# A change to a kernel

A Trainium2 kernel in raw Bass. Each change is traced through the code before it is run; then its result is given, and at the end why.

## The inputs

The reference program's inputs, by name, type and shape:

~~~text
x: float32 [4, 256, 256]
ctx_512: float32 [4, 256, 64]
L0_attn_cos: float32 [512, 16]
L0_attn_sin: float32 [512, 16]
L0_attn_Wq: float32 [256, 256]
L0_attn_Wk: float32 [256, 256]
L0_attn_Wv: float32 [256, 256]
L0_attn_Wo: float32 [256, 256]
L0_xattn_W0: float32 [8, 64, 32]
L0_xattn_a_self0: float32 [8, 32]
L0_xattn_a_neigh0: float32 [8, 32]
L0_xattn_b0: float32 [8, 32]
L0_xattn_W1: float32 [8, 256, 32]
L0_xattn_a_self1: float32 [8, 32]
L0_xattn_a_neigh1: float32 [8, 32]
L0_xattn_b1: float32 [8, 32]
L0_ffn_w1: float32 [682, 256]
L0_ffn_w3: float32 [682, 256]
L0_ffn_w2: float32 [256, 682]
L1_attn_Wq: float32 [256, 256]
L1_attn_Wk: float32 [256, 256]
L1_attn_Wv: float32 [256, 256]
L1_attn_Wo: float32 [256, 256]
L1_xattn_Wq: float32 [2048, 256]
L1_xattn_w_kc_q: float32 [16, 128, 192]
L1_xattn_w_kc_kv: float32 [16, 128, 64]
L1_xattn_W_qr: float32 [16, 192, 64]
L1_xattn_W_kr: float32 [16, 64, 64]
L1_xattn_Wo: float32 [256, 2048]
L1_ffn_gate_kernel: float32 [256, 8]
L1_ffn_wi_0: float32 [8, 256, 256]
L1_ffn_wi_1: float32 [8, 256, 256]
L1_ffn_wo: float32 [8, 256, 256]
~~~

## The kernel

This version passes the check below. Parts that the changes do not touch are left out, as marked.

~~~python
from contextlib import ExitStack
import numpy as np
import concourse.bass as bass
from concourse import mybir
F32 = mybir.dt.float32
F32R = mybir.dt.float32r
BF16 = mybir.dt.bfloat16
U32 = mybir.dt.uint32
ALU = mybir.AluOpType
ACT = mybir.ActivationFunctionType
AX = mybir.AxisListType
P = 128
B, S, D = 4, 256, 256
NPAIR = 2
TILES = B * S // P
TPP = TILES // NPAIR
PT = TPP * P
CTX = 64
GH, GO = 8, 32
HID = 682
HC = 6
HP = HC * P
# ... lines 23 to 27 left out
GN = 2 * NPAIR * GH * 2
# ... lines 29 to 35 left out
def build_decoder(nc, x, x_t, ctx_rows, ctx_t, wa, gat_w0, gat_w1, gat_a, gat_b, ffn1, ffn3, ffn2,
# ... lines 37 to 39 left out
    with ctx:
        def sb(name, shape, dt=F32):
            return ctx.enter_context(nc.sbuf_tensor(name, shape, dt))
        def sem(name):
            return ctx.enter_context(nc.semaphore(name))
# ... lines 45 to 50 left out
        def carve(region, at, *dims, rows=P):
            n = int(np.prod(dims))
            v = region[0:rows, at:at + n]
            if len(dims) == 2:
                v = v.rearrange("p (a b) -> p a b", a=dims[0])
            elif len(dims) == 3:
                v = v.rearrange("p (a b c) -> p a b c", a=dims[0], b=dims[1])
            return v
        X = sb("X", [P, TILES, D])
# ... lines 60 to 65 left out
        ident = sb("ident", [P, P])
# ... lines 67 to 82 left out
        ternary, E1 = over(("ternary", 2 * 2 * HP + HC * D, F32R), ("E1", 8 * PT))
        w1t, w3t = carve(ternary, 0, 2, HP), carve(ternary, 2 * HP, 2, HP)
        w2t = carve(ternary, 4 * HP, HC, D)
        ctx_lat_t = carve(E1, 0, 8, PT)
        abs_sum = sb("abs_sum", [P, 3])
        half_scale = sb("half_scale", [P, 3])
        neg_half = sb("neg_half", [P, 3])
        full_scale = sb("full_scale", [P, 3])
        out_scale = sb("out_scale", [P, 1])
        MW = sb("MW", [P, 6144])
        mq, mkcq = carve(MW, 0, 8, D), carve(MW, 2048, 2, 8, P, rows=QCH)
        mqr, mkr = carve(MW, 4096, 8, MCQ, rows=MR), carve(MW, 5632, 8, MR, rows=MR)
        raw = [carve(MW, a, b) for a, b in ((0, 2 * HP), (2 * HP, 2 * HP), (4 * HP, HC * D))]
        mkckv, mo = carve(MW, 0, MH, CTX), carve(MW, 1024, MH, D)
# ... lines 97 to 115 left out
        A1, RA, RF = over(("A1", 12416), ("RA", 4096 + 2 * HC * PT, F32R), ("RF", 10240, F32R))
        R1, = over(("R1", 1024, F32R))
        ft = [carve(A1, 1024 * i, TPP, D) for i in range(2)]
        mask = [carve(A1, 2048 + 1024 * i, TPP, D) for i in range(2)]
        sneg = [carve(A1, 4096 + 32 * i, TPP, GH) for i in range(2)]
        tneg, a2, nl = carve(A1, 4160, 2, 512), carve(A1, 5184, 2, 512), carve(A1, 6208, 2, 512)
        eb, pb, ptb = carve(A1, 7232, 2, 512), carve(A1, 8256, 3, 512), carve(A1, 9792, 2, 512)
# ... lines 123 to 129 stand in the diff
        a_den = carve(A1, 11856, TPP, 2, 8)
        a_bc = carve(A1, 0, 4, D)
        vp, t1, t2 = carve(A1, 0, TPP, 512), carve(A1, 2048, 512), carve(A1, 2560, 512)
        roped, rp = carve(A1, 3072, 2, 512), carve(A1, 4096, 2, 2048)
        pd, ns_d = carve(A1, 8192, 4, 384), carve(A1, 9728, 3, 384)
        qkt, atd, ptd = carve(RD, 0, 16, PT), carve(E1, 0, 4, PT), carve(E1, 2048, 2, 384)
        nmin_d, sum_d = sb("nmin_d", [P, 4, 2]), sb("sum_d", [P, 4, 2])
# ... lines 137 to 140 left out
        logits, top8, top_i = (carve(A1, 10240 + 64 * i, TILES, NE) for i in range(3))
        top_f = carve(A1, 10432, TILES, 8)
        gap, w_first, w_second = (carve(A1, 10496 + 8 * i, TILES) for i in range(3))
        pick1, pick2, combine = (carve(A1, 10520 + 64 * i, TILES, NE) for i in range(3))
        fold_g, fold_b = carve(A0, 0, 2, 512, rows=QCH), carve(A0, 1024, 512)
        kv_cos, kv_sin = carve(A0, 2048, TILES, CTX), carve(A0, 2560, TILES, CTX)
        bank = [ctx.enter_context(nc.psum_tensor(f"bank{i}", [P, 512], F32)) for i in range(8)]
        names = ("xt0 xt1 x wa ident block wg0 wg1 ga gb ctxt ctxr sel tri rope mrope iota ffn1 ffn3 ffn2 "
                 "wd fold_r0 fold_b0 fold_q0 fold_r1 fold_b1 fold_q1 fold2 gate").split()
        ld = {n: sem("ld_" + n) for n in names}
        slot_ld = [sem(f"ld_slot{i}") for i in range(4)]
        stored = sem("stored")
        consts_ready, casts_ready = sem("consts"), sem("casts")
        pool_link, dve_link = sem("pool_link"), sem("dve_link")
        y_ready, r_done, stats_ready, rstd_ready = sem("y_ready"), sem("r_done"), sem("stats"), sem("rstd_s")
        x_ready, xt_ps, xt_ready, xl_ready = sem("x_ready"), sem("xt_ps"), sem("xt_ready"), sem("xl_ready")
        q_ps, kv_ps, f_min, f_exp, f_done, v_done = (sem("a_" + n) for n in "q_ps kv_ps min exp feat v".split())
        kva_ps, kvm_done, nd_ps, a_tok_done, at_ps, at_done = (sem("a_" + n) for n in "kva_ps kvm nd_ps tok at_ps at".split())
# ... lines 159 to 166 stand in the diff
        d_t1, d_s, d_max, d_exp, d_pt, d_evd, d_eva, d_av, d_fin = (
            sem("d_" + n) for n in "t1 s max exp pt evd eva av fin".split())
        fo_g, fo_gs, fo_b, fo_bs, fo_c, fo_cs, fo_e, fo_es = (
            sem("fo_" + n) for n in "g gs b bs c cs e es".split())
        kvr_done, kvt_ps, kvt_done, qc_ps, qc_done = (sem("e_" + n) for n in "kvr kvt_ps kvt qc_ps qc".split())
        e_s, e_max, e_exp, e_rec, e_norm, e_pt, e_evd, e_eva, e_av, e_ctx = (
            sem("e_" + n) for n in "s max exp rec norm pt evd eva av ctx".split())
        lg_ps, gap_done, gap_ready, gap_exp = (sem("f_" + n) for n in "lg_ps lg gap gap_exp".split())
        m_h, m_silu, m_g, m_y, m_acc = (sem("m_" + n) for n in "h silu g y acc".split())
        m_w_hi, m_w_lo, m_x_hi, m_x_lo, m_g_hi, m_g_lo = (sem("m_" + n) for n in "w_hi w_lo x_hi x_lo g_hi g_lo".split())
        block = ctx.enter_context(nc.Block())
        def wait_moved(eng, by_dve, by_act, n):
            eng.wait_ge(by_act if n % 2 else by_dve, n // 2 + 1)
        def moved(by_dve, by_act, n):
            return (by_act if n % 2 else by_dve), n // 2 + 1
        @block.sync
        def _(sp):
            def load(dst, src, what):
                sp.dma_start(dst, src).then_inc(ld[what], 16)
# ... lines 186 to 189 left out
            load(ident[:], c_ident, "ident")
            load(X[:], x, "x")
            for src, dst, what in zip((ffn1, ffn3, ffn2), raw, ("ffn1", "ffn3", "ffn2")):
                load(dst, src, what)
# ... lines 194 to 205 left out
            sp.wait_ge(quant, 3)
# ... lines 207 to 209 left out
            load(MW[:, 0:2048], m_q[:, 0:2048], "fold_q0")
            sp.wait_ge(y_ready, TILES)
            sp.dma_start(WA[:, 0:1536], wd_qkv).then_inc(ld["wd"], 16)
            sp.dma_start(WA[:, 1536:2560], wd_o).then_inc(ld["wd"], 16)
# ... lines 214 to 219 left out
            load(MW[:, 0:2048], m_q[:, 2048:4096], "fold_q1")
# ... lines 221 to 224 left out
            for e in range(NE):
                if e >= 4:
                    sp.wait_ge(m_w_lo, e - 3)
                sp.dma_start(MW[:, (e % 4) * 1536:(e % 4 + 1) * 1536], moe[:, e, :]).then_inc(slot_ld[e % 4], 16)
            for p in range(NPAIR):
                sp.wait_ge(x_ready, 5 * TILES + TPP * (p + 1))
                sp.dma_start(out[:, TPP * p:TPP * (p + 1), :], X[:, TPP * p:TPP * (p + 1), :]).then_inc(stored, 16)
            sp.wait_ge(stored, 16 * NPAIR)
        @block.tensor
        def _(pe):
            freed = [()] * 8
            def claim(b, *freed_by):
                for s_, v_ in freed[b]:
                    pe.wait_ge(s_, v_)
                freed[b] = freed_by
                return bank[b]
            def transpose(dst, src):
                return pe.transpose(dst, src, ident[:])
            def norm_transposes(L, p):
                pe.wait_ge(x_ready, L * TILES + TPP * (p + 1))
                for c in range(2):
                    n = (2 * (L - 1) + p) * 2 + c
                    ps = claim(6 + c, (xl_ready, n + 1) if L == 1 else (xt_ready, n + 1))
                    for tt in range(TPP):
                        last = transpose(ps[:, tt * P:(tt + 1) * P], X[:, TPP * p + tt, c * P:(c + 1) * P])
                    last.then_inc(xt_ps, 1)
            def project_out(L, p, banks, lhs, rhs, chunks):
                for tt in range(TPP):
                    n = L * TILES + TPP * p + tt
                    if tt % 2 == 0:
                        ps = claim(banks[tt // 2], (r_done, n + 2))
# ... lines 256 to 259 left out
            def project_in(p):
                pe.wait_ge(ld[f"xt{p}"], 16)
                if p == 0:
                    pe.wait_ge(ld["wa"], 16)
                for oc in range(2):
                    ps = claim(oc, (f_done, 6 * p + oc + 1))
# ... lines 266 to 269 left out
                for tt in range(TPP):
                    ps = claim(2 + tt, (f_done, 6 * p + tt + 3), (v_done, TPP * p + tt + 1))
# ... lines 272 to 275 left out
            def linear_attention(p):
                for j in range(2):
                    ps = claim(6 + j, (kvm_done, 2 * p + j + 1))
# ... lines 279 to 286 left out
                for tt in range(TPP):
                    ps = claim(tt, (a_tok_done, TPP * p + tt + 1))
# ... lines 289 to 294 left out
            def linear_out(p):
                ps = [claim(4 + c, (at_done, 2 * p + c + 1)) for c in range(2)]
# ... lines 297 to 303 left out
            def node_features(lp, step):
# ... lines 305 to 307 left out
                elif l == 0:
                    pe.wait_ge(ld["ctxt"], 16)
                    pe.wait_ge(wg_done, 1)
                else:
                    pe.wait_ge(b_h, 4 * p + 4)
# ... lines 313 to 318 left out
                if step < TPP:
                    ps = claim(6 + step % 2, (ft_done, TPP * lp + step + 1))
# ... lines 321 to 325 left out
                ps = claim(6, (trow_done, lp + 1))
                for c in range(nch):
                    last = pe.matmul(ps[0:TR, :], weights(c, GF, GW), nodes(c, 0, PT),
                                     start=(c == 0), stop=(c == nch - 1))
                last.then_inc(tr_ps, 1)
            def neighbour_rows(hh):
                lp, h = hh // GH, hh % GH
                if h == 0:
                    pe.wait_ge(trow_done, lp + 1)
                ps = claim(h % 2, (b_tc, hh + 1))
# ... lines 336 to 342 stand in the diff
                                         pb[:, n % 3, s * S + mt * P:s * S + (mt + 1) * P])
                last.then_inc(b_pt, 1)
            def gat_mix(n):
                lp, i = n // 16, n % 16
                h, j = i // 2, i % 2
# ... lines 348 to 354 stand in the diff
                                     ptb[:, n % 2, mt * S:(mt + 1) * S], start=(mt == 0), stop=(mt == 1))
                last.then_inc(b_av, 1)
            def gat_out(p):
                pe.wait_ge(b_h, 8 + 4 * p + 4)
                for tt in range(TPP):
                    n = TILES + TPP * p + tt
                    if tt % 2 == 0:
                        ps = claim(6 + tt // 2, (r_done, n + 2))
# ... lines 363 to 366 left out
            def stage_b():
# ... lines 368 to 372 left out
                for k in range(GN + 6):
                    if k % 2 == 0 and 2 <= k // 2 + 1 < GN // 2:
                        neighbour_rows(k // 2 + 1)
                    if 3 <= k < GN + 3:
                        gat_turn(k - 3)
                    if 5 <= k < GN + 5:
# ... lines 379 to 386 left out
            def weight_sums():
                pe.wait_ge(abs_done, 3)
                ps = claim(5, (sums_done, 1))
                pe.matmul(ps[:, 0:3], ones[:], abs_sum[:], start=True, stop=True).then_inc(sum_ps, 1)
            def stage_c(p):
                pe.wait_ge(quant, 3)
                pe.wait_ge(xl_ready, 2 * (p + 1))
                for k in range(HC):
                    n = HC * p + k
                    for part, w in enumerate((w1t, w3t)):
                        ps = claim(2 * part + n % 2, (c_g, n + 1))
                        for i, (c, x_) in enumerate((c, x_) for c in range(2) for x_ in (xl[p], xh[p])):
# ... lines 399 to 403 left out
                for tt in range(TPP):
                    n = 2 * TILES + TPP * p + tt
                    if tt % 2 == 0:
                        ps = claim(4 + tt // 2, (r_done, n + 2))
                    for i, (k, g_) in enumerate((k, g_) for k in range(HC) for g_ in (hg_lo, hg_hi)):
                        if tt == 0:
                            pe.wait_ge(c_lo, HC * p + k + 1)
                        last = pe.matmul(ps[:, (tt % 2) * D:(tt % 2 + 1) * D], g_[:, k, tt * P:(tt + 1) * P],
                                         w2t[:, k, :], start=(i == 0), stop=(i == 2 * HC - 1))
                    last.then_inc(y_ready, 1)
            def fold_queries(w, product, i, b_):
                if product == "g":
                    if i == 0:
                        pe.wait_ge(ld[f"fold_r{w}"], 32)
                    ps = claim(b_, (fo_gs, 2 * w + i + 1))
# ... lines 419 to 424 left out
                elif product == "b":
                    ps = bank[b_]
                    if i == 0:
                        pe.wait_ge(fo_gs, 2 * w + 2)
                        pe.wait_ge(ld[f"fold_b{w}"], 16)
                        claim(b_, (fo_bs, w + 1))
# ... lines 431 to 437 left out
                else:
                    c, ps = i // 2, bank[b_]
                    if i % 2 == 0:
                        pe.wait_ge(fo_bs, w + 1)
                        pe.wait_ge(ld[f"fold_q{w}"], 16)
                        claim(b_, (fo_cs, 2 * w + c + 1))
# ... lines 444 to 448 left out
            def fold_outputs():
                pe.wait_ge(ld["fold2"], 32)
                for q in range(4):
                    ps = claim(q, (fo_es, q + 1))
# ... lines 453 to 456 left out
            def stage_d(p):
                pe.wait_ge(ld["wd"], 32)
                pe.wait_ge(xt_ready, 4 + 2 * (p + 1))
                for tt in range(TPP):
                    n = TPP * p + tt
                    t = (TPP * p + tt) * P
                    ps, ps2 = claim(n % 2, (d_t1, n + 1)), claim(2 + n % 2, (d_v, n + 1))
# ... lines 464 to 489 left out
                def mix(i):
                    n, j, h = 32 * p + i, i // AH, i % AH
                    g = 8 * p + 4 * j + h // 4
                    b_ = 5 + g % 2
# ... lines 494 to 528 left out
            def stage_e(p):
# ... lines 530 to 556 left out
                def mix(i):
                    n, j, h = 32 * p + i, i // MH, i % MH
                    g = 8 * p + 4 * j + h // 4
                    b_ = 5 + g % 2
                    if h % 4 == 0:
                        claim(b_, (e_ctx, g + 1))
                    wait_moved(pe, e_evd, e_eva, n)
                    q = 64 * (h % 2)
                    for lt in range(2):
                        last = pe.matmul(bank[b_][q:q + 64, (h // 2 % 2) * S:(h // 2 % 2 + 1) * S],
# ... lines 567 to 579 left out
            def gate(p):
                pe.wait_ge(xt_ready, 12 + 2 * (p + 1))
                pe.wait_ge(ld["gate"], 16)
                ps = claim(4, (gap_done, p + 1))
# ... lines 584 to 589 left out
            def expert_in(e, p):
# ... lines 591 to 593 left out
                for mc in range(2):
                    n = (2 * e + p) * 2 + mc
                    for part in range(2):
                        ps = claim(2 * part + n % 2, (m_g, n + 1))
                        products = [(w_, x_, c) for c in range(2) for w_, x_ in
                                    ((w_lo[u], x_hi[p]), (w_hi[u], x_lo[p]), (w_hi[u], x_hi[p]))]
                        for i, (w_, x_, c) in enumerate(products):
# ... lines 601 to 603 left out
            def expert_out(e, p):
                g, u = 2 * e + p, e % 2
                pe.wait_ge(m_g_lo, 2 * g + 2)
                for tp in range(2):
                    ps = claim(4 + 2 * (g % 2) + tp, (m_acc, TPP * g + 2 * tp + 2))
                    for tt in range(2 * tp, 2 * tp + 2):
                        products = [(g_, w_, mc) for mc in range(2) for g_, w_ in
                                    ((g_lo, w_hi[u]), (g_hi, w_lo[u]), (g_hi, w_hi[u]))]
                        for i, (g_, w_, mc) in enumerate(products):
# ... lines 613 to 620 left out
            pe.wait_ge(ld["ident"], 16)
# ... lines 622 to 649 left out
        def _(act):
            def copy(dst, src, scale=1.0):
                return act.activation(dst, src, ACT.Copy, scale=scale)
            def norm_moves(L, p):
                for c in range(2):
                    n = (2 * (L - 1) + p) * 2 + c
                    act.wait_ge(xt_ps, n + 1)
                    if L == 1:
                        copy(xh[p][:, c, :], bank[6 + c][:]).then_inc(xt_ready, 1)
                        continue
                    if L == 4:
                        copy(x_hi[p][:, c, :], bank[6 + c][:]).then_inc(m_x_hi, 1)
                    copy(XT[:, c, p * PT:(p + 1) * PT], bank[6 + c][:]).then_inc(xt_ready, 1)
            def stage_a(p):
                for i in range(6):
                    n = 6 * p + i
                    if i < TPP:
                        act.wait_ge(kv_ps, TPP * p + i + 1)
                        copy(vo[p][:, i, :, 0:P], bank[2 + i][:, D:2 * D].rearrange("p (c n) -> p c n", c=2))\
                            .then_inc(v_done, 1)
# ... lines 670 to 675 stand in the diff
                    copy(at0[:, c, :], bank[4 + c][:]).then_inc(at_done, 1)
            def node_features(lp, step):
                u = lp % 2
                if lp >= 2 and step == 0:
                    act.wait_ge(b_e, 16 * (lp - 1))
                    act.wait_ge(b_a2, 16 * (lp - 1))
                if step < TPP:
                    act.wait_ge(ft_ps, TPP * lp + step + 1)
                    copy(ft[u][:, step, :], bank[6 + step % 2][:, 0:GH * GO])
                    copy(sneg[u][:, step, :], bank[6 + step % 2][:, GH * GO:GH * GO + GH], -1.0).then_inc(ft_done, 1)
                else:
                    act.wait_ge(tr_ps, lp + 1)
                    copy(trow[u], bank[6][0:TR, :], -1.0).then_inc(tr_done, 1)
            def neighbour_rows(hh):
# ... lines 690 to 693 left out
                copy(tneg[:, hh % 2, :], bank[hh % 2][:]).then_inc(b_tc, 1)
            def stage_b():
# ... lines 696 to 698 left out
                for k in range(GN + 8):
                    if k % 2 == 0 and k // 2 + 1 < GN // 2:
                        neighbour_rows(k // 2 + 1)
                    if 1 <= k <= GN:
                        n = k - 1
                        act.wait_ge(b_e, n + 1)
                        if n >= 3:
                            act.wait_ge(b_pt, n - 2)
                        if n >= 4:
                            act.wait_ge(b_norm, n - 3)
                        for s in range(2):
                            last = act.activation(pb[:, n % 3, s * S:(s + 1) * S], eb[:, n % 2, s * S:(s + 1) * S],
                                                  ACT.Exp, bias=nmax_b[:, n % 4, s:s + 1], scale=-1.0,
# ... lines 712 to 722 stand in the diff
                        act.wait_ge(b_m, f + 1)
                        act.activation(g_m[:, f % 2, :], g_m[:, f % 2, :], ACT.Exp).then_inc(b_em, 1)
                    if k - 1 in FOLDS:
                        fold_queries(*FOLDS[k - 1])
                    if 8 <= k % 16 < 13 and k // 16 < 3:
                        node_features(k // 16 + 1, k % 16 - 8)
            def fold_queries(w, product, i, b_):
                if product == "g":
                    act.wait_ge(fo_g, 2 * w + i + 1)
                    copy(fold_g[:, i, :], bank[b_][0:QCH, :]).then_inc(fo_gs, 1)
                elif product == "b" and i == 3:
                    act.wait_ge(fo_b, w + 1)
                    copy(fold_b, bank[b_][:]).then_inc(fo_bs, 1)
                elif product == "c" and i % 2:
                    c = i // 2
                    act.wait_ge(fo_c, 2 * w + c + 1)
                    copy(WC[:, c, w * 512:(w + 1) * 512], bank[b_][:]).then_inc(fo_cs, 1)
            def fold_outputs():
                for q in range(4):
                    act.wait_ge(fo_e, q + 1)
                    copy(WE[:, 2 * q:2 * q + 2, :], bank[q][:].rearrange("p (a n) -> p a n", a=2)).then_inc(fo_es, 1)
            def stage_c(p):
                if p:
                    act.wait_ge(y_ready, 2 * TILES + TPP)
                for k in range(HC + 1):
                    n = HC * p + k
                    if k < HC:
# ... lines 750 to 754 left out
                    if k:
                        act.wait_ge(c_g, n)
                        copy(hg_hi[:, k - 1, :], hg[:, (n - 1) % 2, :]).then_inc(c_hi, 1)
            def turn_context():
                for p in range(NPAIR):
                    act.wait_ge(kvt_ps, p + 1)
                    copy(KVT[:, p * PT:(p + 1) * PT], bank[6 + p][:]).then_inc(kvt_done, 1)
            def stage_d(p):
                if p == 0:
                    act.wait_ge(d_zero, 1)
                def move_heads(tt):
                    for part in range(4):
                        n = 4 * (TPP * p + tt) + part
                        act.wait_ge(rp_ps, n + 1)
                        copy(qkt[:, 4 * part:4 * part + 4, tt * P:(tt + 1) * P],
                             bank[4 + part][:].rearrange("p (c n) -> p c n", c=4)).then_inc(d_qkt, 1)
                for tt in range(TPP):
                    n = TPP * p + tt
                    act.wait_ge(qkv_ps, n + 1)
                    copy(vp[:, tt, :].rearrange("p (h i) -> p h i", h=AH)[:, :, 0:AD],
# ... lines 775 to 780 left out
                    for a, to in enumerate((slots[:, 0, :, 0:2, :], slots[:, 1, :, 0::2, :])):
                        last = copy(to, v[:, a, :, :].unsqueeze(2).broadcast_to([P, AH, 2, AD]))
# ... lines 783 to 786 left out
                for k in range(36):
                    if k < 32:
# ... lines 789 to 792 left out
                        for s in range(2):
                            o, w = (0, P) if s == 0 else (P, 2 * P)
                            last = act.activation(pd[:, n % 4, o:o + w], ns_d[:, n % 3, o:o + w], ACT.Exp,
                                                  bias=nmin_d[:, n % 4, s:s + 1], scale=-1.0,
                                                  accum_out=sum_d[:, n % 4, s:s + 1])
                        last.then_inc(d_exp, 1)
                    i = k - 4
                    if i >= 0 and i % 2:
# ... lines 801 to 804 left out
                        copy(ptd[:, i % 2, :], bank[3 + i % 2][:, 0:384]).then_inc(d_eva, 1)
            def stage_e(p):
                for m in range(8):
# ... lines 808 to 811 left out
                    copy(qc[:, m, :], bank[m % 4][:]).then_inc(qc_done, 1)
                for k in range(39):
                    if k < 32:
# ... lines 815 to 818 left out
                        for s in range(2):
                            last = act.activation(pe_[:, k % 4, s * S:(s + 1) * S], bank[k % 3][:, s * S:(s + 1) * S],
                                                  ACT.Exp, bias=nmax_e[:, n % 4, s:s + 1],
                                                  accum_out=sum_e[:, n % 4, s:s + 1])
                        last.then_inc(e_exp, 1)
                    i = k - 4
                    if 0 <= i < 32 and i % 2:
# ... lines 826 to 829 left out
                        copy(pte[:, i % 2, :], bank[3 + i % 2][:]).then_inc(e_eva, 1)
                    i = k - 6
                    if i >= 0 and i % 4 == 3:
                        n, q = 32 * p + i, i // 4
                        act.wait_ge(e_av, n + 1)
                        copy(ctx_lat_t[:, 2 * (q % 4):2 * (q % 4) + 2, (q // 4) * S:(q // 4 + 1) * S],
                             bank[5 + q % 2][:].rearrange("p (a n) -> p a n", a=2)).then_inc(e_ctx, 1)
            def expert_weights(e):
# ... lines 838 to 840 left out
                copy(w_hi[e % 2].rearrange("p a b n -> p (a b n)"), MW[:, (e % 4) * 1536:(e % 4 + 1) * 1536])\
# ... lines 842 to 846 left out
            def expert_in(e, p):
# ... lines 848 to 853 left out
                    act.activation(silu_m[:, n % 2, :], bank[n % 2][:], ACT.Silu).then_inc(m_silu, 1)
                if g >= 2:
                    act.wait_ge(m_y, 2 * (g - 1))
                for mc in range(2):
                    n = 2 * g + mc
                    act.wait_ge(m_g, n + 1)
                    copy(g_hi[:, n % 4, :], gm[:, n % 2, :]).then_inc(m_g_hi, 1)
                if p == 0 and 1 <= e < NE - 1:
# ... lines 862 to 867 stand in the diff
            norm_moves(1, 0)
            stage_c(0)
            norm_moves(1, 1)
            turn_context()
            stage_c(1)
            fold_outputs()
            norm_moves(2, 0)
            stage_d(0)
# ... lines 876 to 889 left out
        def _(dve):
            links = [0]
            def link(ins):
                links[0] += 1
                ins.then_inc(dve_link, 1)
                dve.wait_ge(dve_link, links[0])
            def gat_weights():
                dve.wait_ge(ld["ga"], 16)
                dve.wait_ge(ld["wg0"], 16)
                dve.wait_ge(ld["wg1"], 16)
                for step, (w, rows, first) in enumerate(((wg0[:, :], CTX, 0), (wg1[:, 0, :], P, 2), (wg1[:, 1, :], P, 2))):
                    for k in range(2):
                        t = prod_tmp[0:rows, :]
                        link(dve.tensor_tensor(t, w[:, 0:GH * GO], a_bc[0:rows, first + k, :], ALU.mult))
                        for o in (GH * GO,) if k == 0 else (GF, GF + 32):
                            last = dve.tensor_reduce(w[:, o:o + GH], t.rearrange("p (h o) -> p h o", h=GH), AX.X, ALU.add)
                        link(last)
                    if rows == CTX or step == 2:
                        dve.sem_inc(wg_done, 1)
            def norm_stats(L, p):
                if L:
                    dve.wait_ge(x_ready, (L - 1) * TILES + TPP * (p + 1))
                for tt in range(TPP):
                    T = TPP * p + tt
                    n = L * TILES + T
                    if L < 5:
                        dve.wait_ge(y_ready, n - tt % 2 + 2)
                        b_ = {0: (6, 7), 1: (6, 7), 2: (4, 5), 3: (3, 4), 4: (3, 4)}[L][tt // 2]
                        y = bank[b_][:, (tt % 2) * D:(tt % 2 + 1) * D]
                        if L == 2:
                            dve.scalar_tensor_tensor(R[:, T, :], y, out_scale[:], X[:, T, :], ALU.mult, ALU.add)\
                               .then_inc(r_done, 1)
                            continue
                        dve.tensor_tensor(R[:, T, :], y, X[:, T, :], ALU.add).then_inc(r_done, 1)
# ... lines 924 to 927 left out
                link(last)
# ... lines 929 to 931 left out
            def norm_scale(L, p):
                dve.wait_ge(rstd_ready, 2 * L + p + 1)
                dve.wait_ge(stats_ready, 2 * L + p + 1)
                for tt in range(TPP):
                    T = TPP * p + tt
                    dve.tensor_scalar(X[:, T, :], R[:, T, :], mean_var[:, T, 0:1], rstd[:, T:T + 1],
                                      ALU.subtract, ALU.mult).then_inc(x_ready, 1)
# ... lines 939 to 941 left out
            def stage_a(p):
                def source(i):
                    return bank[i][:] if i < 2 else bank[i][:, 0:D]
                for k in range(7):
                    if k < 6:
                        n = 6 * p + k
                        dve.wait_ge(q_ps if k < 2 else kv_ps, (2 * p + k + 1) if k < 2 else (TPP * p + k - 1))
                        if k >= 2:
                            dve.wait_ge(v_done, TPP * p + k - 1)
                        if n >= 3:
                            dve.wait_ge(f_done, n - 2)
                        w = 512 if k < 2 else D
                        dve.tensor_scalar(fmin[:, n % 3, 0:w], source(k), 0.0, None, ALU.min).then_inc(f_min, 1)
                    if k >= 1:
                        i = k - 1
                        n = 6 * p + i
                        dve.wait_ge(f_exp, n + 1)
                        w = 512 if i < 2 else D
                        o = qf[p][:, i, :] if i < 2 else kf[p][:, i - 2, :]
                        dve.scalar_tensor_tensor(o, source(i), 0.0, fmin[:, n % 3, 0:w], ALU.max, ALU.add)\
                           .then_inc(f_done, 1)
            def linear_attention(p):
                if p == 0:
                    dve.wait_ge(ld["block"], 16)
                else:
                    dve.wait_ge(nd_ps, TPP)
                for j in range(2):
                    dve.wait_ge(kva_ps, 2 * p + j + 1)
                    for c in range(2):
                        last = dve.tensor_tensor(kvm[:, j, c, :], bank[6 + j][:, c * NV:(c + 1) * NV],
                                                 block_mask[:], ALU.mult)
# ... lines 973 to 975 left out
                for tt in range(TPP):
# ... lines 977 to 982 left out
                    link(dve.tensor_scalar(d, num_den[:, :, P:NV], 1e-6, None, ALU.add))
                    link(dve.reciprocal(d, d))
                    for c in range(2):
                        last = dve.tensor_tensor(a_tok[:, n % 2, c * P:(c + 1) * P].rearrange("p (h i) -> p h i", i=AD),
                                                 num_den[:, c, 0:P].rearrange("p (h i) -> p h i", i=AD),
                                                 d[:, c, :].unsqueeze(2).broadcast_to([P, 8, AD]), ALU.mult)
                    last.then_inc(a_tok_done, 1)
            def gat_mask(lp):
# ... lines 991 to 994 left out
                link(dve.tensor_scalar(mask[lp % 2][:, :, :], X[:, TPP * p:TPP * (p + 1), :], 1.0, -1e10,
                                       ALU.subtract, ALU.mult))
            def split_rows(lp):
                dve.wait_ge(tr_done, lp + 1)
                rest = trow[lp % 2][32:TR, :]
                dve.scalar_tensor_tensor(rest, bank[6][32:TR, :], -1.0, rest.bitcast(F32), ALU.mult, ALU.subtract)\
                   .then_inc(trow_done, 1)
            def stage_b():
                split_rows(0)
                for k in range(GN + 9):
# ... lines 1005 to 1007 left out
                    if 0 <= n < GN:
                        dve.wait_ge(b_exp, n + 1)
                        dve.reciprocal(sum_b[:, n % 4, :], sum_b[:, n % 4, :]).then_inc(b_rec, 1)
                    if k < GN and k % 16 == 0:
                        gat_mask(k // 16)
                    if k < GN:
# ... lines 1014 to 1020 left out
                        for s in range(2):
                            last = dve.scalar_tensor_tensor(
                                nl[:, n % 2, s * S:(s + 1) * S], tneg[:, h % 2, j * S:(j + 1) * S],
                                sneg[lp % 2][:, 2 * j + s, h % GH:h % GH + 1], a2[:, n % 2, s * S:(s + 1) * S],
                                ALU.add, ALU.min)
                        last.then_inc(b_lr, 1)
                        dve.wait_ge(b_lr, n + 1)
                        if n >= 2:
                            dve.wait_ge(b_exp, n - 1)
                        for s in range(2):
                            last = dve.tensor_tensor_reduce(eb[:, n % 2, s * S:(s + 1) * S], nl[:, n % 2, s * S:(s + 1) * S],
# ... lines 1032 to 1043 stand in the diff
                        f = 4 * lp + 2 * g + j
                        dve.wait_ge(b_av, n + 1)
                        if f >= 2:
                            dve.wait_ge(b_h, f - 1)
                        ps = bank[4 + 2 * g + j][:, 0:S]
                        bias = gbias[:, 2 * (lp // 2) + g:2 * (lp // 2) + g + 1]
                        dve.tensor_scalar(g_v[:, j, :], ps, bias, 0.0, ALU.add, ALU.max)
                        dve.tensor_scalar(g_m[:, j, :], ps, bias, 0.0, ALU.add, ALU.min).then_inc(b_m, 1)
                    n = k - 8
                    if 0 <= n < GN and n // 2 % 4 == 3:
                        lp, g, j = n // 16, n // 8 % 2, n % 2
                        f = 4 * lp + 2 * g + j
                        dve.wait_ge(b_em, f + 1)
                        dve.wait_ge(b_m, f + 1)
                        dve.scalar_tensor_tensor(ht[lp % 2][:, g, j * S:(j + 1) * S], g_m[:, j, :], -1.0, g_v[:, j, :],
                                                 ALU.add, ALU.add).then_inc(b_h, 1)
                    if k == 20:
                        context_rope()
                    if k == 48 + 11:
# ... lines 1063 to 1073 stand in the diff
                    last = dve.tensor_scalar(dst[:], bank[5][:, 0:3], f / (HID * D), None, ALU.mult)
                last.then_inc(sums_done, 1)
            def ternary_weights():
                dve.wait_ge(sums_done, 1)
                dve.tensor_tensor(out_scale[:], full_scale[:, 1:2], full_scale[:, 2:3], ALU.mult)
                for i, w in enumerate(raw):
# ... lines 1080 to 1088 stand in the diff
                dve.wait_ge(ld["mrope"], 16)
                kv, hf = KVR[:, :, 0, :], CTX // 2
                dve.wait_ge(y_ready, TILES)
                for s in range(2):
                    dve.tensor_tensor(kv_cos[:, s::2, :], kv[:, s::2, :],
                                      mrope[:, 0, s, :].unsqueeze(1).broadcast_to([P, B, CTX]), ALU.mult)
                    for a in range(2):
                        last = dve.tensor_tensor(kv_sin[:, s::2, a * hf:(a + 1) * hf], kv[:, s::2, (1 - a) * hf:(2 - a) * hf],
                                                 mrope[:, 1, s, a * hf:(a + 1) * hf].unsqueeze(1).broadcast_to([P, B, hf]),
                                                 ALU.mult)
                link(last)
                for a in range(2):
                    last = dve.tensor_tensor(KVR[:, :, a, :], kv_cos[:, :, :], kv_sin[:, :, :], ALU.add)
                last.then_inc(kvr_done, 1)
            def x_rest(p):
                for c in range(2):
                    dve.wait_ge(xt_ready, 2 * p + c + 1)
                    dve.tensor_tensor(xl[p][:, c, :], bank[6 + c][:], xh[p][:, c, :].bitcast(F32), ALU.subtract)\
                       .then_inc(xl_ready, 1)
            def stage_c(p):
# ... lines 1109 to 1112 left out
                for k in range(HC + 1):
                    n = HC * p + k
                    if k < HC:
# ... lines 1116 to 1118 left out
                        dve.tensor_tensor(hg[:, n % 2, :], silu_c[:, n % 2, :], bank[2 + n % 2][:], ALU.mult)\
                           .then_inc(c_g, 1)
                    if k:
                        dve.wait_ge(c_hi, n)
                        dve.wait_ge(c_g, n)
                        dve.tensor_tensor(hg_lo[:, k - 1, :], hg[:, (n - 1) % 2, :], hg_hi[:, k - 1, :].bitcast(F32),
                                          ALU.subtract).then_inc(c_lo, 1)
            def stage_d(p):
                if p == 0:
                    dve.wait_ge(d_zero, 1)
                    dve.wait_ge(ld["tri"], 16)
                    dve.wait_ge(ld["rope"], 16)
                def rest(n):
# ... lines 1132 to 1134 left out
                    for a, hi, lo in ((0, slice(0, 2), slice(2, 4)), (1, slice(0, 4, 2), slice(1, 4, 2))):
                        last = dve.tensor_tensor(slots[:, a, :, lo, :], v[:, a, :, :].unsqueeze(2).broadcast_to([P, AH, 2, AD]),
                                                 slots[:, a, :, hi, :], ALU.subtract)
                    last.then_inc(d_lo, 1)
                for tt in range(TPP):
# ... lines 1140 to 1148 left out
                    dve.tensor_tensor(heads(t1), qk, table(0, 0, AD), ALU.mult)
                    for a in range(2):
                        last = dve.tensor_tensor(heads(t2)[:, :, :, a * hf:(a + 1) * hf],
                                                 qk[:, :, :, (1 - a) * hf:(2 - a) * hf],
                                                 table(1, a * hf, (a + 1) * hf), ALU.mult)
# ... lines 1154 to 1158 left out
                    dve.tensor_tensor(roped[:, n % 2, :], t1, t2, ALU.add).then_inc(d_rope, 1)
# ... lines 1160 to 1165 left out
                for k in range(38):
# ... lines 1167 to 1171 left out
                    if k < 32:
# ... lines 1173 to 1176 left out
                        for s in range(2):
                            o, w = (0, P) if s == 0 else (P, 2 * P)
                            last = dve.tensor_tensor_reduce(ns_d[:, n % 3, o:o + w], bank[k % 3][:, s * S:s * S + w],
                                                            tri[:, 2 * P - w:2 * P], 1.0, BIG, ALU.add, ALU.min,
# ... lines 1181 to 1195 left out
            def stage_e(p):
                for k in range(37):
# ... lines 1198 to 1202 left out
                    if k < 32:
# ... lines 1204 to 1207 left out
                        dve.tensor_reduce(nmax_e[:, n % 4, :], bank[k % 3][:].rearrange("p (s n) -> p s n", s=2),
                                          AX.X, ALU.max, negate=True).then_inc(e_max, 1)
# ... lines 1210 to 1216 left out
            def gate(p):
# ... lines 1218 to 1224 left out
                link(last)
                dve.tensor_tensor(gap[:, a:b], top8[:, a:b, 1], top8[:, a:b, 0], ALU.subtract).then_inc(gap_ready, 1)
                for T in range(a, b):
                    last = dve.max_index(top_i[:, T, :].bitcast(U32), top8[:, T, :], logits[:, T, :])
                link(last)
                link(dve.tensor_copy(top_f[:, a:b, :], top_i[:, a:b, :].bitcast(U32)))
                dve.wait_ge(gap_exp, p + 1)
                link(dve.tensor_scalar(w_first[:, a:b], gap[:, a:b], 1.0, None, ALU.add))
                link(dve.reciprocal(w_first[:, a:b], w_first[:, a:b]))
                link(dve.tensor_tensor(w_second[:, a:b], w_first[:, a:b], gap[:, a:b], ALU.mult))
                if p == 0:
                    dve.wait_ge(ld["iota"], 16)
                for T in range(a, b):
                    dve.tensor_scalar(pick1[:, T, :], iota8[:], top_f[:, T, 0:1], w_first[:, T:T + 1], ALU.is_equal, ALU.mult)
                    last = dve.tensor_scalar(pick2[:, T, :], iota8[:], top_f[:, T, 1:2], w_second[:, T:T + 1],
                                             ALU.is_equal, ALU.mult)
                link(last)
                link(dve.tensor_tensor(combine[:, a:b, :], pick1[:, a:b, :], pick2[:, a:b, :], ALU.add))
            def expert_gates(e, p):
# ... lines 1244 to 1246 left out
                for mc in range(2):
# ... lines 1248 to 1251 left out
                    dve.tensor_tensor(gm[:, n % 2, :], silu_m[:, n % 2, :], bank[2 + n % 2][:], ALU.mult).then_inc(m_g, 1)
                for mc in range(2):
# ... lines 1254 to 1256 left out
                    dve.tensor_tensor(g_lo[:, n % 4, :], gm[:, n % 2, :], g_hi[:, n % 4, :].bitcast(F32), ALU.subtract)\
                       .then_inc(m_g_lo, 1)
            def token_rest(p):
                for c in range(2):
                    dve.wait_ge(m_x_hi, 2 * p + c + 1)
                    dve.wait_ge(xt_ready, 12 + 2 * p + c + 1)
                    dve.tensor_tensor(x_lo[p][:, c, :], XT[:, c, p * PT:(p + 1) * PT], x_hi[p][:, c, :].bitcast(F32),
                                      ALU.subtract).then_inc(m_x_lo, 1)
            def expert_sum(e, p):
                g = 2 * e + p
                for tt in range(TPP):
                    T, n = TPP * p + tt, TPP * g + tt
                    dve.wait_ge(m_y, 2 * g + tt // 2 + 1)
                    if e:
                        dve.wait_ge(m_acc, n - TILES + 1)
                    else:
                        dve.wait_ge(x_ready, 4 * TILES + T + 1)
# ... lines 1274 to 1288 stand in the diff
            linear_attention(1)
            norm_scale(0, 0)
            norm(0, 1)
            ternary_weights()
            dve.wait_ge(ld["gb"], 16)
            stage_b()
            norm_stats(1, 1)
            x_rest(0)
# ... lines 1297 to 1327 left out
        def _(pool):
            links = [0]
            def link(ins):
                links[0] += 1
                ins.then_inc(pool_link, 1)
                pool.wait_ge(pool_link, links[0])
            def inverse_std(L, p):
                a, b = TPP * p, TPP * (p + 1)
                pool.wait_ge(stats_ready, 2 * L + p + 1)
                if L:
                    pool.wait_ge(rstd_ready, 2 * (L - 1) + p + 1)
                link(pool.tensor_scalar(veps[:, a:b], mean_var[:, a:b, 1], LN_EPS, None, ALU.add))
                pool.tensor_tensor(rstd[:, a:b], veps[:, a:b], minus_half[:], ALU.pow).then_inc(rstd_ready, 1)
            for p in range(NPAIR):
                pool.memset(vo[p][:, :, :, P:NV], 1.0)
            pool.memset(minus_half[:], -0.5)
            pool.memset(wg0[:, GF + GH:GF + 32], 0.0)
# ... lines 1345 to 1351 stand in the diff
                if n >= 2:
                    pool.wait_ge(b_lr, n - 1)
                for s in range(2):
                    last = pool.tensor_scalar(a2[:, n % 2, s * S:(s + 1) * S], tneg[:, h % 2, j * S:(j + 1) * S],
                                              sneg[n // 16 % 2][:, 2 * j + s, h % GH:h % GH + 1], 0.2, ALU.add, ALU.mult)
                last.then_inc(b_a2, 1)
            fifth(0)
            for k in range(GN + 3):
                if k + 1 < GN:
                    fifth(k + 1)
                n = k - 2
                if 0 <= n < GN:
                    pool.wait_ge(b_rec, n + 1)
                    for s in range(2):
                        w = pb[:, n % 3, s * S:(s + 1) * S]
                        last = pool.tensor_scalar(w, w, sum_b[:, n % 4, s:s + 1], 1.0, ALU.mult, ALU.mult)
                    last.then_inc(b_norm, 1)
                if k == 48 + 11:
                    inverse_std(1, 0)
            inverse_std(1, 1)
            pool.wait_ge(y_ready, 2 * TILES)
            pool.memset(vp, 0.0).then_inc(d_zero, 1)
            inverse_std(2, 0)
            inverse_std(2, 1)
            def divide(p, reciprocals, divided, probs, sums, spans):
                for i in range(32):
                    n = 32 * p + i
                    pool.wait_ge(reciprocals, n + 1)
                    for s, (a, b) in enumerate(spans):
                        w = probs[:, n % 4, a:b]
                        last = pool.tensor_scalar(w, w, sums[:, n % 4, s:s + 1], 1.0, ALU.mult, ALU.mult)
                    last.then_inc(divided, 1)
            def expert_weights(e):
                pool.wait_ge(m_w_hi, e + 1)
                pool.tensor_tensor(w_lo[e % 2].rearrange("p a b n -> p (a b n)"), MW[:, (e % 4) * 1536:(e % 4 + 1) * 1536],
                                   w_hi[e % 2].rearrange("p a b n -> p (a b n)").bitcast(F32), ALU.subtract)\
                    .then_inc(m_w_lo, 1)
            for p in range(NPAIR):
                divide(p, d_rec, d_norm, pd, sum_d, ((0, P), (P, 3 * P)))
                inverse_std(3, p)
            for p in range(NPAIR):
                expert_weights(p)
                divide(p, e_rec, e_norm, pe_, sum_e, ((0, S), (S, 2 * S)))
                inverse_std(4, p)
            for e in range(2, NE):
                expert_weights(e)
            for p in range(NPAIR):
                inverse_std(5, p)
INPUTS = ("x x_t ctx_rows ctx_t wa gat_w0 gat_w1 gat_a gat_b ffn1 ffn3 ffn2 wd_qkv wd_o m_q m_kcq m_qr m_kr "
          "m_kckv m_o gate_w moe c_ident c_block c_tri c_rope c_mrope c_sel c_iota").split()
def constants():
    ident = np.eye(P, dtype=np.float32)
# ... lines 1404 to 1421 left out
    return dict(c_ident=ident, c_block=np.concatenate([blocks, blocks[:, ::AD]], 1), c_tri=tri, c_rope=rope,
                c_mrope=mrope, c_sel=sel, c_iota=iota)
def lay_out(i):
    def chunks(w, rows=P):
        return w.reshape(-1, rows, w.shape[-1]).transpose(1, 0, 2)
    def zeros_like_rows(n, w):
        return np.zeros((n, w.shape[-1]), w.dtype)
# ... lines 1429 to 1442 left out
    a["ffn2"] = chunks(np.concatenate([w2, zeros_like_rows(HP - HID, w2)], 0)).reshape(P, -1)
# ... lines 1444 to 1457 left out
def kernel(**inputs):
# ... lines 1459 to 1464 left out
    for name in INPUTS:
        a = np.ascontiguousarray(arrays[name])
        feed[name + "_dram"] = a
        args.append(nc.dram_tensor(name + "_dram", a.shape, mybir.dt.from_np(a.dtype), kind="ExternalInput").ap())
# ... lines 1469 to 1473 left out
~~~

## The check

Each version is built for the chip and then run in the instruction-level simulator with its race detector on. The run must end, and the outputs must be finite and agree with the reference within bounds. A version can fail by a data race, a semaphore race, a deadlock, NaN or inf, wrong values, a read of memory that it has not written, or a refusal by the build. The simulator fills memory that was never written with NaN and refuses most reads of bytes that still belong to an earlier tile.

## Change 1, to the kernel above

~~~diff
--- before.py
+++ after.py
@@ -123,7 +123,7 @@
         g_v, g_m = carve(A1, 10816, 2, D), carve(A1, 11328, 2, D)
         nmax_b, sum_b = carve(A1, 11840, 4, 2), carve(A1, 11848, 4, 2)
         trow = [carve(R1, 512 * i, PT, rows=TR) for i in range(2)]
-        below = carve(A1, 2048, HC * D)
+        below, abs_w = carve(A1, 2048, 3, HC * D), carve(A1, 6656, HC * D)
         hg_hi, hg_lo = carve(RA, 4096, HC, PT), carve(RA, 4096 + HC * PT, HC, PT)
         hg = carve(A1, 4096 + 2 * HC * PT, 2, PT)
         fmin, a_tok, at0 = carve(A1, 8256, 3, 512), carve(A1, 9792, 2, D), carve(A1, 10816, 2, PT)
@@ -159,8 +159,8 @@
         wg_done, ft_ps, ft_done, tr_ps, tr_done, trow_done, tb_ps = (
             sem("b_" + n) for n in "wg ft_ps ft tr_ps tr trow tb".split())
         b_tc, b_a2, b_lr, b_e, b_exp, b_rec, b_norm = (sem("b_" + n) for n in "tc a2 lr e exp rec norm".split())
-        b_pt, b_evd, b_eva, b_av, b_m, b_em, b_h = (sem("b_" + n) for n in "pt evd eva av m em h".split())
-        sum_ps, sums_done, abs_done, quant = (sem("c_" + n) for n in "sum_ps sums abs quant".split())
+        b_pt, b_ev, b_av, b_m, b_em, b_h = (sem("b_" + n) for n in "pt ev av m em h".split())
+        sum_ps, sums_done, abs_done, below_done, quant = (sem("c_" + n) for n in "sum_ps sums abs below quant".split())
         h1_ps, c_silu, c_g, c_hi, c_lo = (sem("c_" + n) for n in "h_ps silu g hi lo".split())
         d_zero, d_hi, d_lo, d_rec, d_norm = sem("d_zero"), sem("d_hi"), sem("d_lo"), sem("d_rec"), sem("d_norm")
         qkv_ps, d_rope, d_v, rp_ps, d_qkt = (sem("d_" + n) for n in "qkv_ps rope v rp_ps qkt".split())
@@ -336,7 +336,7 @@
                 pe.matmul(ps[:], sel_r[:, h, :], trow[lp % 2], start=True, stop=True).then_inc(tb_ps, 1)
             def gat_turn(n):
                 pe.wait_ge(b_norm, n + 1)
-                ps = claim(2 + n % 2, moved(b_evd, b_eva, n))
+                ps = claim(2 + n % 2, (b_ev, n + 1))
                 for mt in range(2):
                     for s in range(2):
                         last = transpose(ps[:, mt * S + s * P:mt * S + (s + 1) * P],
@@ -348,7 +348,7 @@
                 b_ = 4 + 2 * (h // 4) + j
                 if h % 4 == 0:
                     claim(b_, (b_m, 4 * lp + 2 * (h // 4) + j + 1))
-                wait_moved(pe, b_evd, b_eva, n)
+                pe.wait_ge(b_ev, n + 1)
                 q = 32 * (h % 4)
                 for mt in range(2):
                     last = pe.matmul(bank[b_][q:q + GO, 0:S], ft[lp % 2][:, 2 * j + mt, h * GO:(h + 1) * GO],
@@ -670,6 +670,12 @@
                     act.wait_ge(f_min, n + 1)
                     w = 512 if i < 2 else D
                     act.activation(fmin[:, n % 3, 0:w], fmin[:, n % 3, 0:w], ACT.Exp).then_inc(f_exp, 1)
+            def weight_abs():
+                for i, (w, what) in enumerate(zip(raw, ("ffn1", "ffn3", "ffn2"))):
+                    act.wait_ge(ld[what], 16)
+                    if i:
+                        act.wait_ge(abs_done, i)
+                    act.activation(abs_w[:, 0:w.shape[1]], w, ACT.Abs, accum_out=abs_sum[:, i:i + 1]).then_inc(abs_done, 1)
             def linear_out(p):
                 act.wait_ge(at_ps, TPP * (p + 1))
                 for c in range(2):
@@ -712,11 +718,11 @@
                                                   accum_out=sum_b[:, n % 4, s:s + 1])
                         last.then_inc(b_exp, 1)
                     n = k - 4
-                    if 0 <= n < GN and n % 2:
+                    if 0 <= n < GN:
                         act.wait_ge(b_pt, n + 1)
                         if n >= 2:
                             act.wait_ge(b_av, n - 1)
-                        copy(ptb[:, n % 2, :], bank[2 + n % 2][:]).then_inc(b_eva, 1)
+                        copy(ptb[:, n % 2, :], bank[2 + n % 2][:]).then_inc(b_ev, 1)
                     n = k - 7
                     if 0 <= n < GN and n // 2 % 4 == 3:
                         f = n // 8 * 2 + n % 2
@@ -862,6 +868,7 @@
                     expert_weights(e + 1)
             stage_a(0)
             stage_a(1)
+            weight_abs()
             linear_out(0)
             linear_out(1)
             stage_b()
@@ -1032,12 +1039,6 @@
                                                             mask[lp % 2][:, 2 * j + s, :], 1.0, BIG, ALU.add, ALU.min,
                                                             nmax_b[:, n % 4, s:s + 1])
                         last.then_inc(b_e, 1)
-                    n = k - 4
-                    if 0 <= n < GN and n % 2 == 0:
-                        dve.wait_ge(b_pt, n + 1)
-                        if n >= 2:
-                            dve.wait_ge(b_av, n - 1)
-                        dve.tensor_copy(ptb[:, n % 2, :], bank[2 + n % 2][:]).then_inc(b_evd, 1)
                     n = k - 6
                     if 0 <= n < GN and n // 2 % 4 == 3:
                         lp, g, j = n // 16, n // 8 % 2, n % 2
@@ -1063,11 +1064,6 @@
                         norm_stats(1, 0)
                     if k == 48 + 14:
                         norm_scale(1, 0)
-            def weight_abs():
-                for i, (w, what) in enumerate(zip(raw, ("ffn1", "ffn3", "ffn2"))):
-                    dve.wait_ge(ld[what], 16)
-                    dve.tensor_reduce(abs_sum[:, i:i + 1], w, AX.X, ALU.add,
-                                      apply_absolute_value=True).then_inc(abs_done, 1)
             def weight_scales():
                 dve.wait_ge(sum_ps, 1)
                 for dst, f in ((half_scale, 0.5), (neg_half, -0.5), (full_scale, 1.0)):
@@ -1080,9 +1076,9 @@
                     if i:
                         dve.wait_ge(quant, i)
                     n = w.shape[1]
-                    link(dve.tensor_scalar(below[:, 0:n], w, neg_half[:, i:i + 1], None, ALU.is_lt))
+                    dve.wait_ge(below_done, i + 1)
                     dve.scalar_tensor_tensor(carve(ternary, 2 * HP * i, n), w, half_scale[:, i:i + 1],
-                                             below[:, 0:n], ALU.is_gt, ALU.subtract).then_inc(quant, 1)
+                                             below[:, i, 0:n], ALU.is_gt, ALU.subtract).then_inc(quant, 1)
                 dve.wait_ge(quant, 3)
             def context_rope():
                 dve.wait_ge(ld["ctxr"], 16)
@@ -1274,15 +1270,13 @@
                     dve.scalar_tensor_tensor(R[:, T, :], bank[4 + 2 * (g % 2) + tt // 2][:, (tt % 2) * D:(tt % 2 + 1) * D],
                                              combine[:, T, e:e + 1], (R if e else X)[:, T, :], ALU.mult, ALU.add)\
                        .then_inc(m_acc, 1)
-            dve.wait_ge(ld["ident"], 16)
+            stage_a(0)
             dve.wait_ge(ld["sel"], 16)
             dve.tensor_copy(sel_r[:], sel[:]).then_inc(casts_ready, 1)
             dve.wait_ge(consts_ready, 1)
             gat_weights()
-            stage_a(0)
             stage_a(1)
             linear_attention(0)
-            weight_abs()
             dve.wait_ge(ld["x"], 16)
             norm_stats(0, 0)
             weight_scales()
@@ -1345,7 +1339,12 @@
             pool.memset(wg1[:, :, GF + GH:GF + 32], 0.0)
             pool.memset(ones[:], 1.0).then_inc(consts_ready, 1)
             inverse_std(0, 0)
-            inverse_std(0, 1)
+            pool.wait_ge(sums_done, 1)
+            for i, w in enumerate(raw):
+                if i == 2:
+                    inverse_std(0, 1)
+                pool.tensor_scalar(below[:, i, 0:w.shape[1]], w, neg_half[:, i:i + 1], 1.0, ALU.is_lt, ALU.mult)\
+                    .then_inc(below_done, 1)
             def fifth(n):
                 h, j = n // 2, n % 2
                 pool.wait_ge(b_tc, h + 1)
~~~

### Trace

1. The diff, hunk by hunk.
- `below` grows to three slabs at A1 2048, and `abs_w` is added at A1 6656.
- `b_evd`/`b_eva` become `b_ev`, and `below_done` is added.
- PE `gat_turn` and `gat_mix` wait on `b_ev` (banks 2 and 3, `ptb`).
- ACT gains `weight_abs` (reads `raw`, writes `abs_w` and `abs_sum`), called after `stage_a(1)`.
- ACT evicts every `ptb` turn; the DVE eviction goes.
- DVE loses `weight_abs`. `ternary_weights` waits `below_done` and reads `below[:, i, 0:n]`.
- DVE start-up: the `ident` wait goes, and `stage_a(0)` precedes `gat_weights`.
- Pool writes the three `below` slabs, with `inverse_std(0, 1)` before the third.

2. Extents in A1, in elements. HP = 768 and HC*D = 1536. `below[0]` is 2048..3584, `below[1]` is 3584..5120, `below[2]` is 5120..6656, and `abs_w` is 6656..8192. Each `raw` width is 1536 (2*HP, 2*HP, HC*D), so the slices fit. Sharers of that span are `mask` 2048..4096, `sneg[0]` 4096..4128, `sneg[1]` 4128..4160, `tneg` 4160..5184, `a2` 5184..6208, `nl` 6208..7232 and `eb` 7232..8256. The old `below`, 2048..3584, met only `mask` in this list. Each new overlap needs an order.

3. Eviction through `b_ev`. ACT at k evicts n = k-4, after `b_pt` n+1 and `b_av` n-1. For n = 0 (k = 4) only `b_pt` 1 is needed. PE `gat_turn(0)` needs `b_norm` 1, which follows the exp that ACT issued at k = 1. At n = 30, PE's claim of bank 2 needs `b_ev` 29, from turn 28, and ACT needs `b_av` 29, from mix 28. PE runs turn 30 and then mix 28 in one trip, and mix 28 needs `b_ev` 29, already evicted at ACT's k = 32. ACT's eviction 30 is at k = 34, after exp 30 at k = 31. The last turn, n = 63, is at k = 67, inside `range(GN + 8)` = 72. There is no cycle, and one semaphore counts one producer. Both readers of the old pair in stage B were renamed.

4. `weight_abs` on ACT. It waits `ld[what]` before reading, and `abs_done` i before rewriting `abs_w`, so its write-after-write is ordered. PE's `weight_sums` waits `abs_done` 3 and DVE's `weight_scales` waits `sum_ps`. Later DVE writes of `nl` and `eb` follow that wait, so `abs_w` is finished by then. `abs_sum` gets one column per pass through the accumulator output, which the Trainium skill's page on ScalarE activation tables describes as an fp32 sum along the free dimension.

5. Pool's three comparisons. `sums_done` 1 follows `sum_ps`, which follows `abs_done` 3, which follows all three ffn loads, so `raw` and `neg_half` are written before Pool reads them. All operands are SBUF, so Pool may take them. The second operation multiplies 0/1 by 1.0, leaving the old value. `below_done` 1, 2, 3 matches DVE's wait for i+1. SP reloads MW only after `quant` 3, which follows each comparison.

6. Could Pool and DVE block each other? DVE's `norm_scale(0, 1)` needs `rstd_ready` 2. Pool gives it after the slab-0 and slab-1 comparisons, which need only `sums_done`, raised by DVE earlier in `weight_scales`. `inverse_std(0, 1)` needs `stats_ready` 2, which DVE raises in `norm(0, 1)` before waiting for `rstd_ready`. This does not deadlock on the printed lines. PE's call order (622-649) is left out.

7. Is `a2` or `tneg` written while DVE still reads `below`? Pool's `fifth(0)` waits `b_tc` 1. ACT raises that after its `tneg` copy, fed by PE's `neighbour_rows(0)`, which does `pe.wait_ge(trow_done, lp + 1)`. `trow_done` 1 comes from DVE's `split_rows(0)`, the first call of its `stage_b()`, after `dve.wait_ge(quant, 3)`. So `tneg` and `a2` come after every read of `below`. `mask` is written by DVE itself after the same wait. These overlaps close.

8. Is `sneg[0]` held back in the same way? ACT writes it in `node_features(0, step)`: `copy(sneg[u][:, step, :], ..., -1.0).then_inc(ft_done, 1)`, 8 elements at A1 4096 + 8*step for steps 0 to 3. These bytes lie inside `below[1]` (3584..5120). For lp = 0, the only printed ACT wait is `ft_ps` 1, since the other waits need `lp >= 2`.

9. Trace `ft_ps` 1 back. PE's layer-0 branch waits `ld["ctxt"]` and `wg_done` 1. The features come from the context, not from the weights that are being quantised or from X. `wg_done` 1 is raised in `gat_weights`, now just after `stage_a(0)`, long before `weight_scales`. The bank claim, `claim(6 + step % 2, ...)`, waits for whatever last freed banks 6 and 7. `norm_stats` shows level 0 using banks 6 and 7, freed at `r_done` 6 and 8 for pair 1. Those increments come from the adds in `norm_stats(0, 1)`. `trow_done` first enters at step TPP's release and in `neighbour_rows`, after all four `sneg` copies.

10. Compare with the readers and writers of `below[1]`. DVE runs `norm(0, 1)` and then `ternary_weights()`, whose i = 1 pass reads 3584..5120 after `quant` 1. `r_done` 6 or 8 is therefore earlier than that read, and the read signals nothing on which ACT waits before its `sneg` copy. Pool's write of `below[1]` needs `sums_done` and raises `below_done` 2, waited on only by DVE. No printed edge leads from either access to ACT's copy.

11. Could an omitted line supply the edge? ACT 696-698, PE 305-307 and 368-372, and PE's call list are left out, so this cannot be fully excluded. `trow_done` itself cannot be the edge: DVE's `split_rows(0)` needs `tr_done` 1, which ACT raises after the `sneg` copies. A wait for `quant` 3 would be needed there, and the previous code had no visible use for it, since old `below` ended at 3584. The Trainium skill's overview states that engines are independent and unsynchronised access to one memory is a real hazard.

12. The consequence. If ACT writes 4096..4128 before DVE's i = 1 read, some comparison results in `below[1]` become negated attention terms. If Pool writes later, `sneg[0]` holds 0/1 values. Either way the race detector sees unordered accesses first.

13. Start-up reorder. `ident` is read by PE, which keeps its own `ld["ident"]` wait, and no printed DVE line reads it. `gat_weights` still follows `consts_ready`. `prod_tmp`'s location is left out. Nothing further is found here.

14. Weighing. The eviction rewrite, `abs_w` and the Pool handshake hold. The enlarged `below[1]` overlays `sneg[0]`, which ACT writes behind only context features and bank frees, with no order against Pool's write or DVE's read. The forecast is a data race in SBUF at A1 4096..4128; the remaining doubt is an unseen wait.

Verdict before the run: it fails with a data race (chance of passing: 10 in 100).

### Result

The version failed with a data race.

~~~text
RaceCondition: Single-core race (core 0)
WRITE(A1) without proper synchronization with prior op WRITE(A1) which is Pool instruction #15, but this WRITE is only synchronized with Pool instructions through #13.
Prior Instruction I-9210 :  PL TensorScalarPtr out=[dt.float32@A1_set+3584:[[12416, 128], [1, 1536]]] in=[dt.float32@MW_set+1536:[[6144, 128], [1, 1536]], dt.float32@neg_half_set+1:[[3, 128], [1, 1]], 1] op0=AluOpType.is_lt reverse0=False op1=AluOpType.mult reverse1=False apply_transpose=False is_tensor_scalar_addr=False is_scalar_tensor_tensor=False is_tensor_tensor_scan=False negate_second_output=False  update:S[c_below]++1
Current Instruction I-4384 : ACT Activation out=[dt.float32@A1_set+4096:[[12416, 128], [1, 8]]] in=[dt.float32@bank6_set+256:[[512, 128], [1, 8]], 0, -1, 0] func=ActivationFunctionType.Copy  update:S[b_ft]++1
~~~

## Trying a fix

Steps 8 to 11 found this fault. Pool #15 is the `below[1]` comparison at A1 3584; the ACT write at 4096, 8 wide, is `sneg[0]` step 0, ordered only through Pool #13. ACT must wait for `quant` before `stage_b()`, covering Pool's write and DVE's read.

~~~diff
--- before.py
+++ after.py
@@ -872,4 +872,5 @@
             linear_out(0)
             linear_out(1)
+            act.wait_ge(quant, 3)
             stage_b()
             norm_moves(1, 0)
~~~

`quant` 3 follows DVE's reads of all three slabs, and each read follows its `below_done`, so both accesses precede the `sneg[0]` copies. No increment of `quant` stays uncounted. The new risk is a deadlock: DVE needs `weight_sums` and layer 0's projections from PE before `quant` 3, and PE's call order is left out. Those likely precede the features, whose bank claims appear to wait on `r_done`. Another hidden overlap in A1 is the smaller doubt. Chance of passing: 86 in 100.

The patched version passed the check.

The run confirms that a wait for `quant` 3 before `stage_b()` removes the reported race without a deadlock; the patched version was not run on a chip. It cures the fault and keeps the whole change. It holds all of ACT's stage B behind the third ternary pass, although `quant` 2 already follows DVE's read of `below[1]`, so that overlap is given up. The forecast's view of PE's order was a guess at left-out lines. No other printed place needs mending.

## Why change 1 failed

The deciding rule is the one the message applies: accesses by two engines to the same bytes, at least one of them a write, need a semaphore path between them. Before the change `below` ended at A1 3584, short of `sneg`, and that layout alone protected the lines. The skill's overview calls unsynchronised access to the same memory a real hazard. On a chip ACT could overwrite comparisons DVE has yet to read, or lose its own data (not run).

The trace in hindsight. Steps 9 and 10 decided it, on the overlap that step 8 named.

Step 2 is false: "Sharers of that span are `mask`..." leaves out, among others, `t1`, `t2`, `roped`, `rp` and, likely through RA, `hg_hi` and `hg_lo`; these belong to later stages and do not change the finding. Step 8 is false: "the only printed ACT wait is `ft_ps` 1" holds for step 0; steps 0 to 3 wait for 1 to 4. Step 11 is false in "A wait for `quant` 3 would be needed there": `quant` 2 already follows both accesses to `below[1]`.

Steps 5, 6, 9, 10 and 11 lean on left-out lines (early SP loads, PE's call order, ACT's stage B opening). The failing run settles step 11's doubt: no unseen edge orders Pool's write before ACT's. The eviction and Pool handshake that steps 3 and 6 accepted stand unaltered in the patched version, which passed.

To carry over. When a scratch buffer in a shared region grows, recompute each slab's extent against every neighbour's carve, and for each new overlap find what orders the last access to the buffer used first before the first write of the other; between two engines that must be a semaphore path.
